# A change to a kernel

A Trainium2 kernel in raw Bass. Each change is traced through the code before it is run; then its result is given, and at the end why.

## The inputs

From the reference program:

~~~python
kernel_name = 'mk_cond_resid_d2_seqx_r8_a7a738'
~~~

The reference program's inputs, by name, type and shape:

~~~text
x: float32 [32, 128, 128]
condB_tauraws: float32 [32]
cond_256: float32 [32, 32]
condB_bn2: float32 [32]
cond_1024: float32 [32, 128]
itok_Sx32_0_1023: int32 [128, 32]
condB_uprev: float32 [32]
mask_SxS_bk0: bool [128, 128]
mask_Sx32_bk1: bool [128, 32]
L0_cond_tau_ctx: float32 []
L0_cond_Wg: float32 [128, 256]
L0_cond_bg: float32 [128]
L0_cond_Wn1: float32 [32, 128]
L0_cond_bn1: float32 [32]
L0_cond_Wsoma: float32 [128, 128]
L0_cond_bsoma: float32 [128]
L0_cond_Wtemp: float32 [128, 128]
L0_cond_btemp: float32 [128]
L0_cond_Wout: float32 [128, 128]
L0_cond_gamma: float32 [128]
L0_cond_beta: float32 [128]
L1_cond_Wq: float32 [128, 128]
L1_cond_bq: float32 [128]
L1_cond_Wk: float32 [128, 128]
L1_cond_bk: float32 [128]
L1_cond_Wv: float32 [128, 128]
L1_cond_bv: float32 [128]
L1_cond_Wo: float32 [128, 128]
L1_cond_bo: float32 [128]
~~~

## The kernel

This version passes the check below. Parts that the changes do not touch are left out, as marked.

~~~python
from contextlib import ExitStack
import numpy as np
import concourse.bass as bass
from concourse import mybir
F32 = mybir.dt.float32
BF16 = mybir.dt.bfloat16
I32 = mybir.dt.int32
U8 = mybir.dt.uint8
ALU = mybir.AluOpType
ACT = mybir.ActivationFunctionType
AX_X = mybir.AxisListType.X
P = 128
B = 32
GB = 4
G = B // GB
W = GB * P
D = 32
Q = 8
NCH = P // Q
NJ = NCH * D // P
H = 16
DH = P // H
K_SPARSE = 32
TERMS_Q = (0, 1, 0, 2, 1, 0)
TERMS_K = (0, 0, 1, 0, 1, 2)
NT = len(TERMS_Q)
KR = NT * DH
SLOT = 64
NU = H // 2
NZ = H // 4
BIG = 1.0e30
NT_RING = 8
SHIFTED_BY_POOL = (0, 1, 3)
SCALE = float(1.0 / np.sqrt(np.float32(DH)))
WCOLS = ["wg_x", "wg_ctx", "wsoma", "wtemp", "wout", "wq", "wk", "wv", "wo"]
COLS = ["bg", "bsoma", "btemp", "bq", "bk", "bmod", "bn1", "tau4"]
C_WN1 = len(COLS)
C_BLEND = C_WN1 + D
C_COLS = C_BLEND + D
R_TAU = 4 * P
R_U = R_TAU + D + 1
R_END = R_U + B
C_LT, C_LTM = 0, P
C_A = 2 * P
C_AM = C_A + NCH * D
C_P = C_AM + NCH * D
C_PM = C_P + D
# ... lines 48 to 54 stand in the diff
             "dense_lam", "cnt_one", "cnt_none"]
ACT_STEPS = ["exp_tau", "softplus", "lt", "exp_blend", "decay_p", "apow", "decay_a", "exp_u", "w_b3", "w_a1", "w_a3"]
def vec(name):
    return VEC_STEPS.index(name) + 1
def scal(name):
    return ACT_STEPS.index(name) + 1
def build(nc, x, w, wn2, cols, rows, consts, ident_in, idx, masks, out):
    with ExitStack() as ctx:
        def sb(name, shape, dt=F32):
            return ctx.enter_context(nc.sbuf_tensor(name, shape, dt))
        def sem(name):
            return ctx.enter_context(nc.semaphore(name))
        ident_sb = sb("ident_sb", [P, P])
# ... lines 68 to 74 stand in the diff
        bl = cols_sb[:, C_BLEND:C_BLEND + D]
        rows_sb = sb("rows_sb", [P, R_END])
        gamma, beta, bo, bv = [rows_sb[:, k * P:k * P + P] for k in range(4)]
        lt = sb("lt", [P, P])
        decay_a = sb("decay_a", [P, NCH, D])
        decay_p = sb("decay_p", [P, D])
        half_bw = sb("half_bw", [P, P])
        lag_a = sb("lag_a", [P, Q, P], BF16)
        lag_b = sb("lag_b", [P, Q, P], BF16)
        mod_pa = [sb(f"mod_pa{u}", [P, W], BF16) for u in range(2)]
        mod_pb = [sb(f"mod_pb{u}", [P, W], BF16) for u in range(2)]
        neg_lc = sb("neg_lc", [P, P])
        not_prior = sb("not_prior", [P, P])
        count_none = sb("count_none", [P, P])
        cnt1 = sb("count_min1", [P, P])
        lncnt = sb("lncnt", [P, P])
        use_b = sb("use_b", [P, B])
        dense_lam = sb("dense_lam", [P, B])
        hb = sb("hb", [P, 5])
        idx_i = sb("idx_i", [P, K_SPARSE], I32)
        masks_sb = sb("masks_sb", [P, P + K_SPARSE], U8)
        idx_m = sb("idx_m", [P, K_SPARSE])
        ident_b = sb("ident_b", [P, P], BF16)
        key_no = sb("key_no", [P, P])
        table_probe = sb("table_probe", [P, 1])
        lam, not_use = sb("lam", [P, B])[:], sb("not_use", [P, B])[:]
        idx_f, im_f = sb("idx_f", [P, K_SPARSE])[:], sb("im_f", [P, K_SPARSE])[:]
        x1b_all = sb("x1b_all", [P, B, P])
        v_all = sb("v_all", [P, B, P])
        q_parts = sb("q_parts", [P, 3, B * P], BF16)
        k_parts = sb("k_parts", [P, 3, B * P], BF16)
        stats = sb("stats", [P, 2, GB, 6])
        moments = sb("moments", [P, 2, GB, 2])
        vareps = sb("vareps", [P, 2, GB])
        rstd = sb("rstd", [P, 2, GB])
        minus_half = sb("minus_half", [P, GB])
        neg_max = sb("neg_max", [P, 2, H])
        rden = sb("rden", [P, 2, H])
        ARENA = 47 * W
        arena = sb("arena", [P, ARENA])
        at = [0]
        def take(n):
            at[0] += n
            assert at[0] <= ARENA, at[0]
            return arena[:, at[0] - n:at[0]]
        xT, th, ctxT, thd, bh = [], [], [], [], []
        somaT, h1T, modT, gT, gn, modn, mod_a, prod = [], [], [], [], [], [], [], []
        for u in range(2):
            four = take(4 * W)
            bh.append(four.rearrange("p (j n) -> p j n", j=NJ))
            xT.append(four[:, 0:W])
            th.append(four[:, W:2 * W])
            ctxT.append(four[:, 2 * W:3 * W])
            thd.append(four[:, 3 * W:4 * W])
# ... lines 129 to 135 stand in the diff
            prod.append([take(W), take(W)])
            modn.append(take(P))
# ... lines 138 to 144 stand in the diff
        one_hot = arena[:, at[0]:at[0] + K_SPARSE * P // 2].bitcast(BF16).rearrange("p (j k) -> p j k", k=P)
        x1T = take(W)
        qk_f = [take(W), take(W)]
        rest = take(W)
        crn, temporalT, tg, sg, ln = gn, [p[1] for p in prod], modT, gT, acc
        mod_rest = [p[0] for p in prod]
        vx = [take(H * D).rearrange("p (h e) -> p h e", h=H) for _ in range(2)]
        nbias = [take(P) for _ in range(2)]
        dtmp = take(P)
        attn = [take(P) for _ in range(2)]
        attnT = [take(P) for _ in range(2)]
        at[0] = 0
        def take_stack():
            return [take(NU * W // 2).bitcast(BF16).rearrange("p (n t) -> p n t", n=NU) for _ in range(2)]
        stack = [take_stack()]
        prob = [take(W) for _ in range(4)]
        probT = [take(W) for _ in range(4)]
        neg_t = [take(W) for _ in range(NT_RING)]
        yout = [take(W).rearrange("p (b c) -> p b c", b=GB) for _ in range(2)]
        oT = [take(W) for _ in range(2)]
        stack.append(take_stack())
        assert at[0] <= last_at
        c_sb = mod_a[1][:, 0:C_END]
        assert C_END <= 4 * W
        pr = bh[1].rearrange("p j n -> p (j n)")
        nt = D + 2
        sp_a, sp_b, sp_c, sp_d, lna = [pr[:, 64 * k:64 * k + nt] for k in range(5)]
        bl_e, bl_m, bl_s, bl_r, bl_4 = pr[:, 320:352], pr[:, 352:353], pr[:, 353:354], pr[:, 354:355], pr[:, 384:512]
        exp_lt, exp_p, apow = pr[:, 640:768], pr[:, 768:800], pr[:, 800:808]
        arg_a = pr[:, 1024:1536]
        exp_a = pr[:, 1536:2048]
        tau34 = sb("tau34", [P, nt])
        weights = arena[:, weights_at:weights_at + 2 * Q * P]
        w_lag = weights[:, 0:Q * P].rearrange("p (q c) -> p q c", q=Q)
        w_rest = weights[:, Q * P:2 * Q * P].rearrange("p (q c) -> p q c", q=Q)
        w_mid = sb("w_mid", [P, Q, P], BF16)
        ps = [ctx.enter_context(nc.psum_tensor(f"ps{u}", [P, 4, W], F32)) for u in range(2)]
        def bank(u, k):
            return ps[u][:, k, :]
        names = (
            "small_loaded const_loaded x_loaded0 x_loaded1 w_loaded idx_loaded vec_step act_step blend_turned "
            "half_set xT_ps xT_ready ctx_ps ctx_ready wg_ps h1_ps soma_ps gate_tanh h1_ready soma_ready modT_ps "
            "modn_begun modn_ps modT_tanh gated_ready modT_ready modn_ready mod_part1 mod_rest_ready mod_part2 "
            "mod_part3 mod_part1b mod_a_ready gn_ps gn_ready lag_ps prod_ready lag_added state_ps bh_ready "
            "cross_ps cross_ready crossT_ps temporal_ready temp_ps temp_tanh mixed_ready out_ps aggr_begun "
            "stats_ready moments_ready vareps_ready rstd_ready centred xb_ready x1_ready x1b_ready "
            "x1T_ps x1T_ready q_ps k_ps v_ps qk_f_ready part1_ready rest1_ready part2_ready part3_ready v_stored "
            "counts_ps table_loaded stack_loaded0 stack_loaded1 logits_begun score_ps negt_ready shifted prob_ready probT_ps "
            "probT_ready pv_ps oT_ready on_ps rden_ready attn_ready attnT_ps attnT_ready y_ps y_ready "
            "y_stored0 y_stored1 lncnt_ready neg_lc_ready v_copied bias_a bias_ready vx_zeroed ")
        s = {n: sem(n) for n in names.split()}
        block = ctx.enter_context(nc.Block())
        def at_start(i, m, before):
            return isinstance(i, int) and 2 * i + m < before
        def grp(i, m, k=1, c=0):
            return i * (2 * k) + (m * k + c)
        def group_cols(i, m):
            return bass.ds(i * (2 * W) + m * W, W)
        def group_rows(i, m):
            return bass.ds(i * (2 * GB) + m * GB, GB)
        def by_row(ap):
            return ap.rearrange("p (b c) -> p b c", b=GB)
        def each_row(ap):
            return ap.unsqueeze(1).broadcast_to([P, GB, P])
        def pipeline(eng, front, step, end):
            front(0, 0)
            for m in range(3):
                step(0, m)
            with eng.Fori(1, G // 2 - 1) as i:
                step(i, 1)
                step(i, 2)
            end()
        x_v = x.rearrange("b t c -> t b c")
        out_v = out.rearrange("b t c -> t b c")
        LAST = G // 2 - 1
        NB2 = 2 * GB
        PEELED = 4
        def row_no(i, n):
            return NB2 * i + n if isinstance(i, int) else PEELED
        def over_rows(eng, step):
            for n in range(PEELED):
                step(0, n)
            with eng.Fori(0, B // NB2 - 1) as i:
                for n in range(PEELED, PEELED + NB2):
                    step(i, n)
            for n in range(PEELED, NB2):
                step(B // NB2 - 1, n)
        EXPS = [1 if z in SHIFTED_BY_POOL else 4 for z in range(NZ)]
        def exps_of(i, c):
            return i * (sum(EXPS) * NB2) + (sum(EXPS) * (c // NZ) + sum(EXPS[:c % NZ]))
        def shifts_of(i, c):
            n = len(SHIFTED_BY_POOL)
            return i * (n * NB2) + (n * (c // NZ) + sum(z in SHIFTED_BY_POOL for z in range(c % NZ)))
        @block.sync
# ... lines 239 to 246 stand in the diff
            for u in range(2):
                sp.sem_inc(s[f"y_stored{u}"], 16)
            def load_x(i, m):
                sp.wait_ge(s["ctx_ps"], grp(i, m, 1, -1))
                sp.wait_ge(s["xb_ready"], grp(i, m, 1, -1))
                sp.dma_start(by_row(xn[m % 2]), x_v[:, group_rows(i, m), :]).then_inc(s[f"x_loaded{m % 2}"], 16)
            with sp.Fori(0, G // 2 - 1) as i:
                for m in (2, 3):
                    load_x(i, m)
            def load_stack(i, u):
                for which, (parts, terms) in enumerate(((q_parts, TERMS_Q), (k_parts, TERMS_K))):
                    for n, part in enumerate(terms):
                        for slot in range(2):
                            r0 = slot * SLOT + n * DH
                            dst = stack[u][which][r0:r0 + DH, :, :]
                            src = parts[slot * SLOT:(slot + 1) * SLOT, part, group_cols(i, u)]
                            sp.dma_start(dst, src).then_inc(s[f"stack_loaded{u}"], 16)
            def store(i, u):
                sp.wait_ge(s["y_ready"], i * NB2 + GB * (u + 1))
                sp.dma_start(out_v[:, group_rows(i, u), :], yout[u]).then_inc(s[f"y_stored{u}"], 16)
            sp.wait_ge(s["cross_ps"], G - 1)
            load_stack(0, 0)
            sp.wait_ge(s["out_ps"], G)
            sp.wait_ge(s["ctx_ps"], G)
            sp.wait_ge(s["xb_ready"], G)
            sp.wait_ge(s["x1b_ready"], G)
            load_stack(0, 1)
            sp.wait_ge(s["part3_ready"], 2 * G)
            with sp.Fori(0, G // 2 - 1) as i:
                for u in range(2):
                    sp.wait_ge(s["score_ps"], i * (NZ * NB2) + NZ * GB * (u + 1))
                    load_stack(i + 1, u)
                    store(i, u)
            for u in range(2):
                store(G // 2 - 1, u)
            sp.wait_ge(s["y_stored0"], 16 + 16 * G // 2)
            sp.wait_ge(s["y_stored1"], 16 + 16 * G // 2)
        @block.tensor
        def _(pe):
            pe.wait_ge(s["small_loaded"], 48)
            def four(out_bank, lhs, rhs, done):
                for b in range(GB):
                    cs = slice(b * P, b * P + P)
                    mm = pe.matmul(out_bank[:, cs], lhs(cs), rhs(cs), start=True, stop=True)
                mm.then_inc(s[done], 1)
            def turned(out_bank, src, done):
                for b in range(GB):
                    cs = slice(b * P, b * P + P)
                    mm = pe.transpose(out_bank[:, cs], src[:, cs], ident)
                mm.then_inc(s[done], 1)
            def f_x(i, m):
                u = m % 2
                pe.wait_ge(s[f"x_loaded{u}"], i * 16 + 16 * (m // 2 + 1))
                if not at_start(i, m, 2):
                    pe.wait_ge(s["temporal_ready"], grp(i, m, 1, -1))
                turned(bank(u, 0), xn[u], "xT_ps")
            def f_context(i, m):
                u = m % 2
                if at_start(i, m, 1):
                    pe.wait_ge(s["vec_step"], vec("lt"))
                four(bank(u, 1), lambda cs: xn[u][:, cs], lambda cs: lt[:], "ctx_ps")
# ... lines 308 to 314 stand in the diff
                u = m % 2
                pe.matmul(bank(u, 2), wt["wg_x"], xT[u], start=True, stop=False)
                pe.wait_ge(s["ctx_ready"], grp(i, m, 1, 1))
                pe.matmul(bank(u, 2), wt["wg_ctx"], ctxT[u], start=False, stop=True).then_inc(s["wg_ps"], 1)
            def f_hidden(i, m):
# ... lines 320 to 330 stand in the diff
                pe.sem_inc(s["modn_begun"], 1)
                for b in range(GB):
                    mm = pe.transpose(bank(u, 1)[:, b * D:b * D + D], modT[u][0:D, b * P:b * P + P], ident[0:D, 0:D])
                mm.then_inc(s["modn_ps"], 1)
            def f_gated(i, m):
                u = m % 2
                pe.wait_ge(s["gated_ready"], grp(i, m, 1, 1))
                turned(bank(u, 2), gT[u], "gn_ps")
            def f_lags(i, m, lags):
                u = m % 2
                for lag in lags:
                    if lag == 0:
                        pe.wait_ge(s["soma_ready"], grp(i, m, 1, 1))
                        pe.wait_ge(s["mod_part3"], grp(i, m, 1, 1))
                        pe.wait_ge(s["mod_part1b"], grp(i, m, 1, 1))
                        if at_start(i, m, 1):
                            pe.wait_ge(s["vec_step"], vec("w_b2"))
                            pe.wait_ge(s["act_step"], scal("w_a3"))
                    if lag == 1:
                        pe.wait_ge(s["modn_ready"], grp(i, m, 1, 1))
                    if lag >= 2:
                        pe.wait_ge(s["prod_ready"], grp(i, m, Q, lag - 1))
                    pe.matmul(bank(u, lag % 2), lag_a[:, lag, :], mod_pa[u][:], start=True, stop=False)
                    pe.matmul(bank(u, lag % 2), lag_b[:, lag, :], mod_pb[u][:], start=False, stop=True)\
                        .then_inc(s["lag_ps"], 1)
            def b_states(i, m, blocks):
                u = m % 2
                for j in blocks:
                    if j == 0:
                        pe.wait_ge(s["gn_ready"], grp(i, m, 1, 1))
                    if j == 0 and not at_start(i, m, 2):
                        pe.wait_ge(s["v_stored"], grp(i, m, 1, -1))
                        pe.wait_ge(s["qk_f_ready"], grp(i, m, 2, -2))
                    if j == 1 and at_start(i, m, 2) and not at_start(i, m, 1):
                        pe.wait_ge(s["vec_step"], vec("cnt_none"))
                    if j >= 2:
                        pe.wait_ge(s["bh_ready"], grp(i, m, NJ, j - 1))
                    for b in range(GB):
                        if j == 0:
                            pe.wait_ge(s["mod_a_ready"], grp(i, m, GB, b + 1))
                        cs = slice(b * P, b * P + P)
                        mm = pe.matmul(bank(u, 2 + j % 2)[:, cs], mod_a[u][:, b * W + j * P:b * W + j * P + P],
                                       gn[u][:, cs], start=True, stop=True)
                    mm.then_inc(s["state_ps"], 1)
            def b_cross(i, m):
# ... lines 376 to 378 left out
                for j in range(NJ):
                    mm = pe.matmul(bank(u, 0)[32 * j:32 * j + 32, :], decay_p[:], bh[u][:, j, :],
                                   start=True, stop=True)
                mm.then_inc(s["cross_ps"], 1)
# ... lines 383 to 390 left out
            def b_out(i, m):
                u = m % 2
                if at_start(i, m, 1):
                    pe.wait_ge(s["vec_step"], vec("w_out"))
                pe.wait_ge(s["mixed_ready"], grp(i, m, 1, 1))
                four(bank(u, 3), lambda cs: sg[u][:, cs], lambda cs: wt["wout"], "out_ps")
            def c_x1T(i, m):
# ... lines 398 to 400 left out
                pe.wait_ge(s["centred"], grp(i, m, GB, GB))
# ... lines 402 to 414 left out
            def c_v(i, m):
                u = m % 2
                pe.wait_ge(s["qk_f_ready"], grp(i, m, 2, 1))
                four(bank(u, 2), lambda cs: x1T[:, cs], lambda cs: wt["wv"], "v_ps")
            def front(i, m):
                f_x(i, m)
                f_soma(i, m)
                pe.wait_ge(s["vec_step"], vec("blend_4"))
                pe.transpose(bank(1, 0)[:, 0:P], bl_4, ident).then_inc(s["blend_turned"], 1)
# ... lines 424 to 430 left out
            def step(i, m):
# ... lines 432 to 439 left out
                if not at_start(i, m, 1):
# ... lines 441 to 444 left out
                if not at_start(i, m, 1):
                    c_q(i, m - 1)
                b_crossT(i, m)
                if not at_start(i, m, 1):
# ... lines 449 to 452 left out
                if not at_start(i, m, 1):
# ... lines 454 to 457 left out
                if at_start(i, m, 1):
                    pe.wait_ge(s["vec_step"], vec(f"hot{K_SPARSE - 1}"))
                    for j in range(K_SPARSE):
                        mm = pe.matmul(bank(1, 3)[:, 0:P], ident_b[:], one_hot[:, j, :],
                                       start=(j == 0), stop=(j == K_SPARSE - 1))
                    mm.then_inc(s["counts_ps"], 1)
# ... lines 464 to 477 left out
            def scores(i, n, z):
                u, b = n // GB % 2, n % GB
# ... lines 480 to 488 left out
                for k in range(4):
                    r0, tile = SLOT * (z % 2), 4 * (z // 2) + k
                    mm = pe.matmul(ps[0][:, c % 2, k * P:k * P + P],
                                   stack[u][0][r0:r0 + KR, tile, b * P:b * P + P],
                                   stack[u][1][r0:r0 + KR, tile, b * P:b * P + P], start=True, stop=True)
                mm.then_inc(s["score_ps"], 1)
            def turn(i, n, z):
# ... lines 496 to 502 left out
                for k in range(4):
                    mm = pe.transpose(ps[0][:, 2 + c % 2, k * P:k * P + P], prob[c % 4][:, k * P:k * P + P], ident)
                mm.then_inc(s["probT_ps"], 1)
            def values(i, n, z):
# ... lines 507 to 514 left out
                for k in range(4):
                    mm = pe.matmul(ps[1][32 * k:32 * k + 32, n % 2, z * P:z * P + P], vx[n % 2][:, 4 * z + k, :],
                                   probT[c % 4][:, k * P:k * P + P], start=True, stop=True)
                mm.then_inc(s["pv_ps"], 1)
            def turn_o(i, n):
# ... lines 520 to 524 left out
                for z in range(NZ):
                    mm = pe.transpose(ps[1][:, 2, z * P:z * P + P], oT[n % 2][:, z * P:z * P + P], ident)
                mm.then_inc(s["on_ps"], 1)
# ... lines 528 to 560 left out
            for z in (NZ - 2, NZ - 1):
                values(i, NB2 - 1, z)
            turn_attn(i, NB2 - 2)
            project(i, NB2 - 2)
            turn_o(i, NB2 - 1)
            turn_attn(i, NB2 - 1)
            project(i, NB2 - 1)
        @block.scalar
        def _(act):
            act.wait_ge(s["x1b_ready"], 1)
            act.activation(table_probe[:], minus_half[:, 0:1], ACT.Exp).then_inc(s["table_loaded"], 1)
            act.wait_ge(s["small_loaded"], 48)
            act.wait_ge(s["vec_step"], vec("neg_abs_tau"))
            act.activation(sp_b, sp_a, ACT.Exp).then_inc(s["act_step"], 1)
            act.wait_ge(s["act_step"], scal("exp_tau"))
            act.activation(sp_c, sp_b, ACT.Ln, bias=1.0).then_inc(s["act_step"], 1)
            def f_x(i, m):
                u = m % 2
                act.wait_ge(s["xT_ps"], grp(i, m, 1, 1))
                act.activation(xT[u], bank(u, 0), ACT.Copy).then_inc(s["xT_ready"], 1)
            def f_context(i, m):
                u = m % 2
                act.wait_ge(s["ctx_ps"], grp(i, m, 1, 1))
                act.activation(ctxT[u], bank(u, 1), ACT.Copy).then_inc(s["ctx_ready"], 1)
            def f_dense(i, m):
                u = m % 2
                act.wait_ge(s["soma_ps"], grp(i, m, 1, 1))
                act.activation(somaT[u], bank(u, 0), ACT.Gelu, bias=col["bsoma"]).then_inc(s["soma_ready"], 1)
                if at_start(i, m, 1):
                    act.wait_ge(s["vec_step"], vec("mod_bias"))
# ... lines 591 to 597 stand in the diff
                act.wait_ge(s["modT_ps"], grp(i, m, 1, 1))
                act.activation(thd[u], bank(u, 1), ACT.Tanh, bias=hb[:, 2:3], scale=0.5).then_inc(s["modT_tanh"], 1)
            def f_modulation_n(i, m):
                u = m % 2
                act.wait_ge(s["modn_ps"], grp(i, m, 1, 1))
                act.activation(modn[u], bank(u, 1)[:, 0:P], ACT.Copy).then_inc(s["modn_ready"], 1)
                act.wait_ge(s["modT_ready"], grp(i, m, 1, 1))
                act.activation(mod_pb[u][64:96, :], modT[u][64:96, :], ACT.Copy).then_inc(s["mod_part1b"], 1)
            def f_gated(i, m):
                u = m % 2
                act.wait_ge(s["gn_ps"], grp(i, m, 1, 1))
                act.activation(gn[u], bank(u, 2), ACT.Copy).then_inc(s["gn_ready"], 1)
            def b_cross(i, m):
                u = m % 2
                act.wait_ge(s["cross_ps"], grp(i, m, 1, 1))
                act.activation(crn[u], bank(u, 0), ACT.Copy).then_inc(s["cross_ready"], 1)
            def b_gate(i, m):
                u = m % 2
                act.wait_ge(s["temp_ps"], grp(i, m, 1, 1))
                act.activation(tg[u], bank(u, 2), ACT.Tanh, bias=hb[:, 1:2], scale=0.5).then_inc(s["temp_tanh"], 1)
            def c_x1T(i, m):
                u = m % 2
                act.wait_ge(s["x1T_ps"], grp(i, m, 1, 1))
                if at_start(i, m, 1):
                    act.wait_ge(s["counts_ps"], 1)
                else:
                    act.wait_ge(s["v_ps"], grp(i, m, 1, 0))
                act.activation(x1T, bank(u, 3), ACT.Copy).then_inc(s["x1T_ready"], 1)
            def c_qk(i, m):
                u = m % 2
                for n, (done, args) in enumerate((("q_ps", dict(bias=hb[:, 3:4], scale=-SCALE)),
                                                  ("k_ps", dict(bias=hb[:, 4:5])))):
                    if not at_start(i, m, 1):
# ... lines 631 to 636 left out
            def front(i, m):
                f_x(i, m)
                act.wait_ge(s["const_loaded"], 16)
                act.wait_ge(s["vec_step"], vec("log_decay"))
                act.activation(exp_lt, c_sb[:, C_LT:C_LT + P], ACT.Exp, scale=lna[:, D + 1:D + 2])\
                    .then_inc(s["act_step"], 1)
                act.wait_ge(s["vec_step"], vec("blend_negmax"))
                act.activation(bl_e, bl, ACT.Exp, bias=bl_m).then_inc(s["act_step"], 1)
                act.activation(exp_p, c_sb[:, C_P:C_P + D], ACT.Exp, scale=lna[:, D:D + 1]).then_inc(s["act_step"], 1)
                act.activation(apow, c_sb[:, C_T:C_T + Q], ACT.Exp, scale=lna[:, D:D + 1]).then_inc(s["act_step"], 1)
                act.wait_ge(s["vec_step"], vec("decay_arg"))
                act.activation(exp_a, arg_a, ACT.Exp).then_inc(s["act_step"], 1)
                act.activation(lam, rows_sb[:, R_U:R_U + B], ACT.Exp, scale=-5.0).then_inc(s["act_step"], 1)
# ... lines 650 to 652 left out
                act.wait_ge(s["vec_step"], vec("w_lag"))
                act.activation(lag_b[96:128], w_lag[96:128], ACT.Copy).then_inc(s["act_step"], 1)
                act.wait_ge(s["vec_step"], vec("w_rest"))
                for r0 in (32, 96):
                    act.activation(lag_a[r0:r0 + 32], w_rest[r0:r0 + 32], ACT.Copy).then_inc(s["act_step"], 1)
                f_modulation_n(i, m)
                f_gated(i, m)
            def step(i, m):
# ... lines 661 to 664 left out
                if not at_start(i, m, 1):
# ... lines 666 to 669 left out
                if not at_start(i, m, 1):
                    c_qk(i, m - 1)
                b_gate(i, m)
                if at_start(i, m, 2) and m == 1:
                    act.wait_ge(s["vec_step"], vec("cnt_one"))
# ... lines 675 to 683 left out
            def exps(i, n, z):
# ... lines 685 to 693 left out
                for k in range(4):
                    act.wait_ge(s["negt_ready"], i * (4 * NZ * NB2) + (4 * c + k + 1))
                    act.activation(prob[c % 4][:, k * P:k * P + P], neg_t[c % NT_RING][:, k * P:k * P + P], ACT.Exp,
                                   bias=neg_max[:, n % 2, 4 * z + k:4 * z + k + 1], scale=-1.0)\
# ... lines 698 to 702 left out
                    act.wait_ge(s["pv_ps"], i * (NZ * NB2) + (c - 3))
                act.activation(probT[c % 4], ps[0][:, 2 + c % 2, :], ACT.Copy).then_inc(s["probT_ready"], 1)
            def move_attn(i, n):
                act.wait_ge(s["attnT_ps"], i * NB2 + (n + 1))
                act.activation(attnT[n % 2], ps[1][:, 3, 0:P], ACT.Copy).then_inc(s["attnT_ready"], 1)
            closing = {(0, 3): c_x1T, (1, 0): c_qk}
            def row_step(i, n):
                for z in range(NZ):
                    if (row_no(i, n), z) in closing:
                        closing[row_no(i, n), z](LAST, 1)
                    move(i, n, z)
                    if z == 2 and row_no(i, n) >= 2:
                        move_attn(i, n - 2)
                    row, quad = n + (z + 3) // NZ, (z + 3) % NZ
                    if row_no(i, row) < B:
                        exps(i, row, quad)
            pipeline(act, front, step, end)
            over_rows(act, row_step)
            move_attn(B // NB2 - 1, NB2 - 2)
            move_attn(B // NB2 - 1, NB2 - 1)
        @block.vector
        def _(dve):
            count = [0]
            def pro(name, ins, waited=True):
                count[0] += 1
                assert VEC_STEPS[count[0] - 1] == name, name
                ins.then_inc(s["vec_step"], 1)
                if waited:
                    dve.wait_ge(s["vec_step"], count[0])
# ... lines 732 to 748 stand in the diff
            pro("lt", dve.tensor_tensor(lt[:], exp_lt, c_sb[:, C_LTM:C_LTM + P], ALU.mult))
            pro("blend_max", dve.tensor_reduce(bl_s, bl, AX_X, ALU.max))
            pro("blend_negmax", dve.tensor_scalar(bl_m, bl_s, -1.0, None, ALU.mult))
            pro("decay_arg", dve.tensor_tensor(arg_a.rearrange("p (k d) -> p k d", d=D),
                                               c_sb[:, C_A:C_A + NCH * D].rearrange("p (k d) -> p k d", d=D),
                                               lna[:, 0:D].unsqueeze(1).broadcast_to([P, NCH, D]), ALU.mult))
            dve.wait_ge(s["act_step"], scal("exp_blend"))
            pro("blend_sum", dve.tensor_reduce(bl_s, bl_e, AX_X, ALU.add))
            pro("blend_recip", dve.reciprocal(bl_r, bl_s))
            pro("blend_4", dve.tensor_scalar(bl_4.rearrange("p (k d) -> p k d", d=D),
                                             bl_e.unsqueeze(1).broadcast_to([P, 4, D]), bl_r, 0.5,
                                             ALU.mult, ALU.mult))
            dve.wait_ge(s["blend_turned"], 1)
            pro("half_bw", dve.tensor_copy(half_bw[:], bank(1, 0)[:, 0:P]))
            dve.wait_ge(s["act_step"], scal("decay_a"))
            pro("decay_p", dve.tensor_tensor(decay_p[:], exp_p, c_sb[:, C_PM:C_PM + D], ALU.mult))
            pro("decay_a", dve.tensor_tensor(decay_a[:].rearrange("p k d -> p (k d)"), exp_a,
                                             c_sb[:, C_AM:C_AM + NCH * D], ALU.mult))
            pro("w_lag", dve.tensor_tensor(w_lag, half_bw[:].unsqueeze(1).broadcast_to([P, Q, P]),
                                           apow.unsqueeze(2).broadcast_to([P, Q, P]), ALU.mult))
            pro("w_a", dve.tensor_copy(lag_a[:], w_lag))
            pro("w_rest", dve.tensor_tensor(w_rest, w_lag, lag_a[:], ALU.subtract))
            pro("w_mid", dve.tensor_copy(w_mid[64:96], w_rest[64:96]))
            pro("w_b2", dve.tensor_tensor(lag_b[64:96], w_rest[64:96], w_mid[64:96], ALU.subtract))
            pro("key_no", dve.tensor_copy(key_no[:], c_sb[:, C_K:C_K + P]))
            pro("w_out", dve.tensor_scalar(wt["wout"], wt["wout"], 0.5, None, ALU.mult))
            def neighbours():
                dve.wait_ge(s["idx_loaded"], 32)
                pro("ident_b", dve.tensor_copy(ident_b[:], ident))
                pro("idx_f", dve.tensor_copy(idx_f, idx_i[:]))
                pro("mask_f", dve.tensor_copy(im_f, masks_sb[:, P:P + K_SPARSE]))
                pro("idx_plus", dve.scalar_tensor_tensor(idx_m[:], idx_f, 1.0, im_f, ALU.add, ALU.mult))
                pro("idx_masked", dve.tensor_scalar(idx_m[:], idx_m[:], -1.0, None, ALU.add))
            def one_hots(first, last):
                for j in range(first, last):
                    pro(f"hot{j}", dve.tensor_scalar(one_hot[:, j, :], key_no[:], idx_m[:, j:j + 1],
                                                     None, ALU.is_equal), waited=False)
            def late_tables():
                pro("not_prior", dve.tensor_scalar(not_prior[:], masks_sb[:, 0:P], -1.0, 1.0, ALU.mult, ALU.add),
                    waited=False)
                dve.wait_ge(s["act_step"], scal("exp_u"))
                pro("lam", dve.tensor_scalar(lam, lam, 10.0, None, ALU.mult))
                pro("use", dve.tensor_scalar(use_b[:], lam, 1.0, None, ALU.is_ge))
                pro("not_use", dve.tensor_scalar(not_use, use_b[:], -1.0, 1.0, ALU.mult, ALU.add))
                pro("dense_lam", dve.tensor_tensor(dense_lam[:], not_use, lam, ALU.mult))
                dve.wait_ge(s["counts_ps"], 1)
                pro("cnt_one", dve.tensor_scalar(cnt1[:], bank(1, 3)[:, 0:P], 1.0, None, ALU.max), waited=False)
                pro("cnt_none", dve.tensor_scalar(count_none[:], bank(1, 3)[:, 0:P], 0.0, BIG,
# ... lines 797 to 799 left out
            def packed(ap, lag):
                return ap[:, 0:(W // Q) * (Q - lag)].rearrange("p (n q) -> p n q", q=Q - lag)
            def f_gated(i, m):
# ... lines 803 to 805 left out
                dve.scalar_tensor_tensor(gT[u], th[u], 1.0, xT[u], ALU.add, ALU.mult).then_inc(s["gated_ready"], 1)
# ... lines 807 to 819 left out
            def f_lags(i, m, lags):
                u = m % 2
                for lag in lags:
                    dve.wait_ge(s["lag_ps"], grp(i, m, Q, lag + 1))
                    if lag == 0:
                        if not at_start(i, m, 2):
# ... lines 826 to 832 left out
            def b_states(i, m, blocks):
                u = m % 2
                for j in blocks:
                    dve.wait_ge(s["state_ps"], grp(i, m, NJ, j + 1))
                    dve.tensor_tensor(by_row(bh[u][:, j, :]), by_row(bank(u, 2 + j % 2)), each_row(half_bw[:]),
# ... lines 838 to 848 left out
            def c_moments(i, m):
                u = m % 2
                dve.wait_ge(s["out_ps"], grp(i, m, 1, 1))
                for b in range(GB):
                    dve.bn_stats(stats[:, u, b, :], bank(u, 3)[:, b * P:b * P + P]).then_inc(s["stats_ready"], 1)
                dve.wait_ge(s["stats_ready"], grp(i, m, GB, GB))
                dve.sem_inc(s["aggr_begun"], 1)
                for b in range(GB):
                    dve.bn_aggr(moments[:, u, b, :], stats[:, u, b, :]).then_inc(s["moments_ready"], 1)
                dve.wait_ge(s["moments_ready"], grp(i, m, GB, GB))
                dve.tensor_scalar(vareps[:, u, :], moments[:, u, :, 1], 1e-5, None, ALU.add)\
                    .then_inc(s["vareps_ready"], 1)
            def c_centre(i, m):
                u = m % 2
                for b in range(GB):
                    cs = slice(b * P, b * P + P)
                    dve.scalar_tensor_tensor(ln[u][:, cs], bank(u, 3)[:, cs], moments[:, u, b, 0:1], gamma,
                                             ALU.subtract, ALU.mult).then_inc(s["centred"], 1)
            def c_residual(i, m):
# ... lines 868 to 870 left out
                dve.wait_ge(s["centred"], grp(i, m, GB, GB))
                if not at_start(i, m, 2):
                    dve.wait_ge(s["x1b_ready"], grp(i, m, 1, 0))
                for b in range(GB):
                    cs = slice(b * P, b * P + P)
                    ins = dve.scalar_tensor_tensor(x1g[u][:, cs], ln[u][:, cs], rstd[:, u, b:b + 1], xb[u][:, cs],
                                                   ALU.mult, ALU.add)
                ins.then_inc(s["x1_ready"], 1)
            def c_rest(i, m, n):
                dve.wait_ge(s["part1_ready"], grp(i, m, 2, n + 1))
                if not (n == 0 and at_start(i, m, 1)):
# ... lines 882 to 896 left out
            def c_values(i, m):
                u = m % 2
                dve.wait_ge(s["v_ps"], grp(i, m, 1, 1))
                dve.tensor_tensor(v_all[:, group_rows(i, m), :], by_row(bank(u, 2)), each_row(bv), ALU.add)\
                    .then_inc(s["v_stored"], 1)
            def front(i, m):
# ... lines 903 to 905 left out
                dve.wait_ge(s["act_step"], scal("w_a3"))
            def step(i, m):
                closes, counts = not at_start(i, m, 1), at_start(i, m, 1)
# ... lines 909 to 923 left out
                if not at_start(i, m, 2):
# ... lines 925 to 928 left out
                if not at_start(i, m, 2):
# ... lines 930 to 933 left out
                if not at_start(i, m, 2):
# ... lines 935 to 955 left out
                if at_start(i, m, 2) and m == 1:
# ... lines 957 to 972 left out
            def logits(i, n, z):
# ... lines 974 to 982 left out
                for k in range(4):
                    cs = slice(k * P, k * P + P)
# ... lines 985 to 999 left out
            def result(i, n):
# ... lines 1001 to 1003 left out
                u, b = n // GB % 2, n % GB
# ... lines 1005 to 1034 left out
        def _(pool):
# ... lines 1036 to 1043 left out
            pool.wait_ge(s["small_loaded"], 48)
            def f_inputs(i, m):
                u = m % 2
                if not at_start(i, m, 2):
                    pool.wait_ge(s["x1_ready"], grp(i, m, 1, -1))
                pool.wait_ge(s[f"x_loaded{u}"], i * 16 + 16 * (m // 2 + 1))
                pool.tensor_tensor(by_row(xb[u]), by_row(xn[u]), each_row(beta), ALU.add).then_inc(s["xb_ready"], 1)
            def f_decayed(i, m, rows_):
                u = m % 2
                pool.wait_ge(s["modn_ready"], grp(i, m, 1, 1))
                for b in rows_:
                    pool.tensor_tensor(mod_a[u][:, b * W:b * W + W].rearrange("p (k d) -> p k d", d=D), decay_a[:],
                                       modn[u][:, b * D:b * D + D].unsqueeze(1).broadcast_to([P, NCH, D]),
                                       ALU.mult).then_inc(s["mod_a_ready"], 1)
            def f_lags(i, m, lags):
                u = m % 2
                for lag in lags:
# ... lines 1061 to 1064 left out
                    pr_ = prod[u][lag % 2][:, 0:(W // Q) * (Q - lag)].rearrange("p (n q) -> p n q", q=Q - lag)
# ... lines 1066 to 1070 left out
            def c_keep(i, m):
                u = m % 2
                pool.wait_ge(s["x1_ready"], grp(i, m, 1, 1))
                pool.tensor_tensor(x1b_all[:, group_rows(i, m), :], by_row(x1g[u]), each_row(bo), ALU.add)\
                    .then_inc(s["x1b_ready"], 1)
            def f_accumulate(i, m):
                f_decayed(i, m, range(0, 3))
                f_lags(i, m, range(1, 5))
                f_decayed(i, m, range(3, GB))
# ... lines 1080 to 1083 left out
            def step(i, m):
                f_inputs(i, m + 1)
                if not at_start(i, m, 1):
# ... lines 1087 to 1089 left out
                if at_start(i, m, 3) and m == 2:
# ... lines 1091 to 1143 left out
_ORDER = ["x", "w", "wn2", "cols", "rows", "consts", "ident", "idx", "masks"]
def shape_constants():
    c = np.zeros((P, C_END), np.float32)
    r = np.arange(P)
    lag = r[None, :] - r[:, None]
    c[:, C_LT:C_LT + P] = np.maximum(lag, 0)
    c[:, C_LTM:C_LTM + P] = lag >= 0
    to_start = np.repeat(np.arange(NCH) * Q, D)[None, :] - r[:, None]
    c[:, C_A:C_A + NCH * D] = np.maximum(to_start, 0)
    c[:, C_AM:C_AM + NCH * D] = to_start > 0
    inside = np.arange(D)[None, :] - (r // D * Q)[:, None]
    c[:, C_P:C_P + D] = np.clip(inside, 0, Q)
    c[:, C_PM:C_PM + D] = (inside >= 0) & (inside < Q)
    c[:, C_T:C_T + Q] = np.arange(Q)[None, :]
    c[:, C_K:C_K + P] = r[None, :]
    return c
def kernel(x, condB_tauraws, cond_256, condB_bn2, cond_1024, itok_Sx32_0_1023, condB_uprev, mask_SxS_bk0,
           mask_Sx32_bk1, L0_cond_tau_ctx, L0_cond_Wg, L0_cond_bg, L0_cond_Wn1, L0_cond_bn1, L0_cond_Wsoma,
           L0_cond_bsoma, L0_cond_Wtemp, L0_cond_btemp, L0_cond_Wout, L0_cond_gamma, L0_cond_beta, L1_cond_Wq,
           L1_cond_bq, L1_cond_Wk, L1_cond_bk, L1_cond_Wv, L1_cond_bv, L1_cond_Wo, L1_cond_bo):
    import concourse.bacc as bacc
    from concourse.bass_utils import run_bass_kernel_spmd
    def arr(a):
        return np.asarray(a)
    order = np.arange(P).reshape(NZ // 2, 2, 4, DH).transpose(1, 3, 0, 2).reshape(P)
    wg = arr(L0_cond_Wg).T
    weights = [wg[0:P], wg[P:2 * P], arr(L0_cond_Wsoma).T, arr(L0_cond_Wtemp).T, arr(L0_cond_Wout).T,
               arr(L1_cond_Wq)[order].T, arr(L1_cond_Wk)[order].T, arr(L1_cond_Wv).T, arr(L1_cond_Wo).T]
    taus = arr(condB_tauraws)
    four = P // D
    bn2 = np.tile(arr(condB_bn2), four)
    columns = {"bg": L0_cond_bg, "bsoma": L0_cond_bsoma, "btemp": L0_cond_btemp, "bq": arr(L1_cond_bq)[order],
               "bk": arr(L1_cond_bk)[order], "bmod": bn2, "bn1": np.tile(arr(L0_cond_bn1), four),
               "tau4": np.tile(taus, four)}
# ... lines 1178 to 1184 stand in the diff
                                arr(L0_cond_tau_ctx).reshape(1), arr(condB_uprev)])[None, :],
        "consts": shape_constants(),
        "ident": np.eye(P, dtype=np.float32),
        "idx": arr(itok_Sx32_0_1023),
        "masks": np.concatenate([arr(mask_SxS_bk0), arr(mask_Sx32_bk1)], axis=1),
    }
    nc = bacc.Bacc("TRN2", target_bir_lowering=False, num_devices=1)
    ins, args = {}, []
    for name in _ORDER:
        a = np.ascontiguousarray(arrays[name])
        ins[f"in_{name}"] = a
        args.append(nc.dram_tensor(f"in_{name}", a.shape, mybir.dt.from_np(a.dtype), kind="ExternalInput").ap())
    out = nc.dram_tensor("out", (B, P, P), F32, kind="ExternalOutput").ap()
    build(nc, *args, out)
    return run_bass_kernel_spmd(nc, [ins], core_ids=[0]).results[0]["out"]
~~~

## The check

Each version is built for the chip and then run in the instruction-level simulator with its race detector on. The run must end, and the outputs must be finite and agree with the reference within bounds. A version can fail by a data race, a semaphore race, a deadlock, NaN or inf, wrong values, a read of memory that it has not written, or a refusal by the build. The simulator fills memory that was never written with NaN and refuses most reads of bytes that still belong to an earlier tile.

## Change 1, to the kernel above

~~~diff
--- before.py
+++ after.py
@@ -48,7 +48,7 @@
 C_T = C_PM + D
 C_K = C_T + Q
 C_END = C_K + P
-VEC_STEPS = ["neg_abs_tau", "neg_relu_tau", "gate_biases", "mod_bias", "q_bias", "k_bias", "log_decay", "lt",
+VEC_STEPS = ["neg_abs_tau", "neg_relu_tau", "gate_biases", "mod_bias", "q_bias", "k_bias"] + [f"wn2_row{b}" for b in range(GB)] + ["log_decay", "lt",
              "blend_max", "blend_negmax", "decay_arg", "blend_sum", "blend_recip", "blend_4", "half_bw", "decay_p",
              "decay_a", "w_lag", "w_a", "w_rest", "w_mid", "w_b2", "key_no", "w_out", "ident_b", "idx_f",
              "mask_f", "idx_plus", "idx_masked"] + [f"hot{j}" for j in range(K_SPARSE)] + ["not_prior", "lam", "use", "not_use",
@@ -68,7 +68,8 @@
         ident = ident_sb[:]
         w_sb = sb("w_sb", [P, len(WCOLS), P])
         wt = {n: w_sb[:, k, :] for k, n in enumerate(WCOLS)}
-        wn2_sb = sb("wn2_sb", [D, P])
+        wn2_sb = sb("wn2_sb", [P, P])
+        wn2_row = sb("wn2_row", [P, GB, P])
         cols_sb = sb("cols_sb", [P, C_COLS])
         col = {n: cols_sb[:, k:k + 1] for k, n in enumerate(COLS)}
         wn1 = cols_sb[:, C_WN1:C_WN1 + D]
@@ -129,7 +130,7 @@
             mod_a.append(take(4 * W))
         for u in range(2):
             somaT.append(take(W))
-            h1T.append(take(W))
+            h1T.append(take(P))
             modT.append(take(W))
             gT.append(take(W))
             gn.append(take(W))
@@ -138,7 +139,7 @@
             weights_at = at[0] - 5 * W - P
         xn = [take(W) for _ in range(2)]
         xb, acc, x1g = [[take(W)] for _ in range(3)]
-        take(W // 2)
+        take(2 * W)
         last_at = at[0]
         for bufs in (xb, acc, x1g):
             bufs.append(take(W))
@@ -239,8 +240,9 @@
         def _(sp):
             for dst, src, done in ((rows_sb[:], rows.broadcast_to([P, R_END]), "small_loaded"),
                                    (cols_sb[:], cols, "small_loaded"), (ident, ident_in, "small_loaded"),
-                                   (by_row(xn[0]), x_v[:, 0:GB, :], "x_loaded0"), (c_sb, consts, "const_loaded"),
-                                   (w_sb[:], w, "w_loaded"), (wn2_sb[:], wn2, "w_loaded"),
+                                   (by_row(xn[0]), x_v[:, 0:GB, :], "x_loaded0"), (wn2_sb[:], wn2, "small_loaded"),
+                                   (c_sb, consts, "const_loaded"),
+                                   (w_sb[:], w, "w_loaded"),
                                    (by_row(xn[1]), x_v[:, GB:2 * GB, :], "x_loaded1"),
                                    (idx_i[:], idx, "idx_loaded"), (masks_sb[:], masks, "idx_loaded")):
                 sp.dma_start(dst, src).then_inc(s[done], 16)
@@ -308,7 +310,7 @@
             def f_soma(i, m):
                 u = m % 2
                 if at_start(i, m, 1):
-                    pe.wait_ge(s["w_loaded"], 32)
+                    pe.wait_ge(s["w_loaded"], 16)
                 pe.wait_ge(s["xT_ready"], grp(i, m, 1, 1))
                 pe.matmul(bank(u, 0), wt["wsoma"], xT[u], start=True, stop=True).then_inc(s["soma_ps"], 1)
             def f_gate(i, m):
@@ -320,11 +322,18 @@
                 u = m % 2
                 if not at_start(i, m, 2):
                     pe.wait_ge(s["centred"], grp(i, m, GB, -GB))
-                pe.matmul(bank(u, 3)[0:D, :], wn1, xT[u], start=True, stop=True).then_inc(s["h1_ps"], 1)
+                for b in range(GB):
+                    mm = pe.matmul(bank(u, 3)[b * D:b * D + D, 0:P], wn1, xT[u][:, b * P:b * P + P],
+                                   start=True, stop=True)
+                mm.then_inc(s["h1_ps"], 1)
             def f_modulation(i, m):
                 u = m % 2
                 pe.wait_ge(s["h1_ready"], grp(i, m, 1, 1))
-                pe.matmul(bank(u, 1), wn2_sb[:], h1T[u][0:D, :], start=True, stop=True).then_inc(s["modT_ps"], 1)
+                if at_start(i, m, 1):
+                    pe.wait_ge(s["vec_step"], vec(f"wn2_row{GB - 1}"))
+                for b in range(GB):
+                    mm = pe.matmul(bank(u, 1)[:, b * P:b * P + P], wn2_row[:, b, :], h1T[u], start=True, stop=True)
+                mm.then_inc(s["modT_ps"], 1)
             def f_modulation_n(i, m):
                 u = m % 2
                 pe.wait_ge(s["modT_ready"], grp(i, m, 1, 1))
@@ -591,7 +600,7 @@
                 act.wait_ge(s["wg_ps"], grp(i, m, 1, 1))
                 act.activation(th[u], bank(u, 2), ACT.Tanh, bias=hb[:, 0:1], scale=0.5).then_inc(s["gate_tanh"], 1)
                 act.wait_ge(s["h1_ps"], grp(i, m, 1, 1))
-                act.activation(h1T[u][0:D, :], bank(u, 3)[0:D, :], ACT.Gelu, bias=col["bn1"][0:D, :])\
+                act.activation(h1T[u], bank(u, 3)[:, 0:P], ACT.Gelu, bias=col["bn1"])\
                     .then_inc(s["h1_ready"], 1)
             def f_modulation(i, m):
                 u = m % 2
@@ -732,17 +741,22 @@
             for n in range(2):
                 dve.memset(mod_pb[n][0:64, :], 0.0).then_inc(s["half_set"], 1)
             dve.memset(lag_b[0:64], 0.0).then_inc(s["half_set"], 1)
+            dve.memset(wn2_row[:], 0.0).then_inc(s["half_set"], 1)
             dve.wait_ge(s["small_loaded"], 48)
             dve.tensor_copy(tau34[:, 0:D], rows_sb[:, R_TAU:R_TAU + D]).then_inc(s["half_set"], 1)
             dve.tensor_copy(tau34[:, D:D + 1], col["tau4"]).then_inc(s["half_set"], 1)
             dve.tensor_copy(tau34[:, D + 1:D + 2], rows_sb[:, R_TAU + D:R_TAU + D + 1]).then_inc(s["half_set"], 1)
-            dve.wait_ge(s["half_set"], 6)
+            dve.wait_ge(s["half_set"], 7)
             pro("neg_abs_tau", dve.scalar_tensor_tensor(sp_a, tau34[:], -1.0, tau34[:], ALU.mult, ALU.min))
             pro("neg_relu_tau", dve.tensor_scalar(sp_d, tau34[:], 0.0, -1.0, ALU.max, ALU.mult))
             pro("gate_biases", dve.tensor_scalar(hb[:, 0:2], cols_sb[:, 0:3:2], 0.5, None, ALU.mult))
             pro("mod_bias", dve.tensor_scalar(hb[:, 2:3], col["bmod"], 0.5, None, ALU.mult))
             pro("q_bias", dve.tensor_scalar(hb[:, 3:4], col["bq"], -SCALE, None, ALU.mult))
             pro("k_bias", dve.tensor_copy(hb[:, 4:5], col["bk"]))
+            dve.wait_ge(s["small_loaded"], 64)
+            for b in range(GB):
+                rows_of = slice(b * D, b * D + D)
+                pro(f"wn2_row{b}", dve.tensor_copy(wn2_row[rows_of, b, :], wn2_sb[rows_of, :]), waited=b == GB - 1)
             dve.wait_ge(s["act_step"], scal("softplus"))
             pro("log_decay", dve.tensor_tensor(lna, sp_d, sp_c, ALU.subtract))
             dve.wait_ge(s["act_step"], scal("lt"))
@@ -1178,7 +1192,7 @@
     arrays = {
         "x": arr(x),
         "w": np.stack(weights, axis=1),
-        "wn2": np.tile(arr(cond_256).T, (1, four)),
+        "wn2": np.tile(arr(cond_256).T, (four, four)),
         "cols": np.concatenate([np.stack([arr(columns[n]) for n in COLS], axis=1), arr(L0_cond_Wn1).T,
                                 arr(cond_1024).T], axis=1),
         "rows": np.concatenate([arr(L0_cond_gamma), arr(L0_cond_beta), arr(L1_cond_bo), arr(L1_cond_bv), taus,
~~~

### Trace

1. The hunks, in order.
 - `VEC_STEPS` gains `wn2_row0` to `wn2_row3` after `k_bias`.
 - `wn2_sb` becomes [P, P], and `wn2_row` [P, GB, P] is new in SBUF.
 - `h1T` shrinks from W to P columns per u in the arena.
 - The pad before `last_at` goes from W // 2 to 2 * W.
 - The `wn2` DMA moves before `consts` and now increments `small_loaded` instead of `w_loaded`.
 - PE's `w_loaded` wait drops from 32 to 16.
 - `f_hidden` writes bank(u, 3) in four 32-partition strips, and `f_modulation` runs four matmuls with `wn2_row[:, b, :]`.
 - The Gelu covers 128 partitions by P columns.
 - DVE adds a memset, a `half_set` wait of 7, a `small_loaded` wait of 64 and four copies.
 - The host tiles `wn2` four by four.

2. Step numbering. `pro` asserts each name in list order. The code runs `k_bias`, then `wn2_row0..3`, then `log_decay`, which is the list's order. Other engines use `vec(name)`, so their thresholds shift with the list. The first three copies use `waited=False`; the fourth waits for its own count, a value needing all prior increments. PE waits `vec(f"wn2_row{GB - 1}")`. Closed.

3. Arena bytes. Two `h1T` cuts remove 2 * (512 - 128) = 768 columns, and the pad grows from 256 to 1024, which adds 768. `last_at` stays at 36W by the printed takes: 16W for `bh` and `mod_a`, then per u 6.5W (somaT 1, h1T 0.25, modT, gT, gn 3, prod 2, modn 0.25), giving 29W; xn 2W, xb/acc/x1g 3W, pad 2W. The second layout sums to 8+4+4+8+2+2+8 = 36W, so its assert holds. `weights_at = at[0] - 5 * W - P` still begins at a `modT` start and spans 4W, so it does not reach `h1T`.

4. Does the shifted overlay expose live bytes? `stack[1]` is 28W to 36W. It now covers the last 0.75W of `prod[1][1]`, `modn[1]`, `xn`, and `xb[0]`, `acc[0]`, `x1g[0]`. `load_stack(0, 1)` waits `out_ps` G, `ctx_ps` G, `xb_ready` G and `x1b_ready` G, which follow the last use of the temporal, input and residual buffers. `neg_t[7]` at 23W to 24W now meets `h1T[1]` and the first quarter of `modT[1]`; its row comes after `out_ps` has consumed the mixed result. The `neg_t` waits stand in left-out lines, so nothing more is decided here.

5. SBUF growth. `wn2_sb` keeps 512 bytes per partition; `wn2_row` adds 4 * 128 * 4 = 2048. The large tensors (arena 96256, `x1b_all` and `v_all` 32768, q and k parts 49152) sum to 178176, and the remaining printed ones add about 28 KiB, so some 6 KiB of 208 KiB remains.

6. The new matmuls. `f_hidden` puts each b at PSUM partitions 0, 32, 64, 96 with M = 32, N = 128: legal column tiles, and one single-shot group per quadrant. `f_modulation` contracts 128 partitions, where `wn2_row[:, b, :]` is zero outside rows b*32 to b*32+31, so it selects batch b of the packed `h1T`. The host tile (four, four) gives every partition strip the same 32 rows, and `bn1` is already tiled by `four`. The four outputs take disjoint columns of bank(u, 1), none accumulating. Values come out as before.

7. Who writes `wn2_row` before the read? The memset increments `half_set`; the printed ones are now 2 + 1 + 1 + 3 = 7, and the wait is 7, so the zeros land before the copies overwrite strips. The copies wait `small_loaded` 64. With four DMAs on that semaphore, 64 means all four landed, so `wn2_sb` is safe. `w_sb` is now alone on `w_loaded`, so 16 is its full count.

8. What of the older waits on `small_loaded`? SP issues in one loop, without a wait between the starts:
 `rows` -> `small_loaded`, `cols` -> `small_loaded`, `ident` -> `small_loaded`, `x` -> `x_loaded0`, `wn2_sb` -> `small_loaded`.
 The total rises from 48 to 64. These waits are unchanged: `pe.wait_ge(s["small_loaded"], 48)`, `act.wait_ge(s["small_loaded"], 48)`, `dve.wait_ge(s["small_loaded"], 48)`, `pool.wait_ge(s["small_loaded"], 48)`. Before the change 48 was the full total, so it needed all three transfers. Can 48 now be met otherwise? rows 16 + cols 16 + wn2 16 = 48 with `ident` still in flight; or ident 16 + cols 16 + wn2 16 with `rows_sb` unfinished; or mixtures of partial counts.

9. Does the queue's order close that? All four are on SP, but issue order is not completion order. The Trainium skill's page "DMA: Bandwidth & Descriptors" says completion is not FIFO per issuing engine, and that two DMAs in flight sharing one semaphore let a wait pass before the earlier one has landed. The `x_loaded0` transfer between them is also only started, not waited on. Nothing holds `wn2` back until the first three are done.

10. What depends on it? After its 48, DVE reads `rows_sb[:, R_TAU:R_TAU + D]` and `col["tau4"]` into `tau34`; PE transposes with `ident` in `f_x`, whose other printed wait on a first trip is `x_loaded0` 16. DVE's wait for 64 comes after the tau reads, and PE reaches the `wn2_row` wait only in `f_modulation`. So the later waits do not cover the tau reads. The suspicion is not closed: the 48 waits can be met by different sets of increments.

11. Deadlock check. `small_loaded` reaches 64 with no engine involved, and DVE's wait for it depends on nothing later. PE's `wn2_row3` wait follows DVE work that needs no PE result. No cycle among printed lines.

12. Weighing. Layout, shapes and numerics hold by the printed lines. The fault is structural and independent of timing: a wait at 48 on a semaphore that four unordered DMAs raise to 64. The unordered reads of `rows_sb` are its consequence, but the ambiguous wait itself is met first, so the forecast is a semaphore race.

Verdict before the run: it fails with a semaphore race (chance of passing: 5 in 100).

### Result

The version failed with a semaphore race.

~~~text
SemaphoreRace: Activation (I-2669) waits for semaphore $100 small_loaded >= 48, which can be met by SP (I-52) (incremented it to 16), SP (I-53) (incremented it to 32), SP (I-54) (incremented it to 48) and also by SP (I-53) (incremented it to 32), SP (I-54) (incremented it to 48), SP (I-56) (incremented it to 64): on hardware the wait may pass after either.
~~~

## Trying a fix

Step 8 found this: Activation I-2669 waits for small_loaded >= 48, met by SP I-52, I-53, I-54 or by I-53, I-54, I-56, the last being the moved wn2 load. That load needs its own semaphore, which leaves all four waits at 48 exact.

~~~diff
--- before.py
+++ after.py
@@ -184,5 +184,5 @@
             return ps[u][:, k, :]
         names = (
-            "small_loaded const_loaded x_loaded0 x_loaded1 w_loaded idx_loaded vec_step act_step blend_turned "
+            "small_loaded wn2_loaded const_loaded x_loaded0 x_loaded1 w_loaded idx_loaded vec_step act_step blend_turned "
             "half_set xT_ps xT_ready ctx_ps ctx_ready wg_ps h1_ps soma_ps gate_tanh h1_ready soma_ready modT_ps "
             "modn_begun modn_ps modT_tanh gated_ready modT_ready modn_ready mod_part1 mod_rest_ready mod_part2 "
@@ -241,5 +241,5 @@
             for dst, src, done in ((rows_sb[:], rows.broadcast_to([P, R_END]), "small_loaded"),
                                    (cols_sb[:], cols, "small_loaded"), (ident, ident_in, "small_loaded"),
-                                   (by_row(xn[0]), x_v[:, 0:GB, :], "x_loaded0"), (wn2_sb[:], wn2, "small_loaded"),
+                                   (by_row(xn[0]), x_v[:, 0:GB, :], "x_loaded0"), (wn2_sb[:], wn2, "wn2_loaded"),
                                    (c_sb, consts, "const_loaded"),
                                    (w_sb[:], w, "w_loaded"),
@@ -754,5 +754,5 @@
             pro("q_bias", dve.tensor_scalar(hb[:, 3:4], col["bq"], -SCALE, None, ALU.mult))
             pro("k_bias", dve.tensor_copy(hb[:, 4:5], col["bk"]))
-            dve.wait_ge(s["small_loaded"], 64)
+            dve.wait_ge(s["wn2_loaded"], 16)
             for b in range(GB):
                 rows_of = slice(b * D, b * D + D)
~~~

Only rows, cols and ident now raise small_loaded, so 48 is its full total, and 16 on wn2_loaded needs the wn2 load alone. The early position of the load is kept. One semaphore more stays below the 256 on the core, of which some are reserved, by the printed names. The remaining risk is a fault the first one hid, likely in the shifted arena, where neg_t[7] meets h1T[1] and the ordering waits are left out. Chance of passing: 86 in 100.

The patched version passed the check.

The run confirms the separate semaphore: the version passed the simulator's check and was not run on a chip. The patch cures the fault. It keeps the early `wn2` load, the strip matmuls and the arena shift, adds no order beyond what DVE's reads of `wn2_sb` need, and costs one semaphore. The risk named in the forecast, `neg_t[7]` over `h1T[1]`, rested on left-out waits; no failure showed there, and no run tested that hunk alone.

## Why change 1 failed

The rule is in the message: different sets of increments must not be able to meet one wait. Before the change `small_loaded` had three DMAs, so 48 was its full total and proved that all three had landed.

A chip could be harmed: the Trainium skill's "DMA: Bandwidth & Descriptors" reports stale data on trn2 when two DMAs in flight share a semaphore. `tau34` could read old bytes; that was not run.

The trace in hindsight. Steps 8 and 9 decided it, and they hold: the unchanged waits count one DMA fewer than the semaphore now has, and completion is not FIFO on SP. Recounted: `last_at` is 36W in both layouts, `half_set` is 7, and printed SBUF use is 207156 bytes against about 212,800, so about 5.5 KiB remain.

Step 4 rested on left-out lines for the `neg_t` waits. The patched version keeps the arena shift, the strip matmuls and the new buffers, and its pass settles those doubts for the simulator only.

To carry over. When a DMA is added to a semaphore that other engines already wait on, recount the total against every existing wait: a wait below the new total no longer proves that the DMAs it counted have landed, unless the added increment is ordered after that wait or after the increments it counted.
